# A change to a kernel

A Trainium2 kernel in raw Bass. Each change is traced through the code before it is run; then its result is given, and at the end why.

## The inputs

The reference program's inputs, by name, type and shape:

~~~text
x: float32 [3125, 256]
src: int32 [50000]
dst: int32 [50000]
L0_gnn_W1_l: float32 [256, 256]
L0_gnn_W1_r: float32 [256, 256]
L0_gnn_b1: float32 [256]
L0_gnn_W2_l: float32 [256, 256]
L0_gnn_W2_r: float32 [256, 256]
L0_gnn_b2: float32 [256]
L0_ffn_router_w: float32 [8, 256]
L0_ffn_w1: float32 [8, 256, 256]
L0_ffn_b1: float32 [8, 256]
L0_ffn_w2: float32 [8, 256, 256]
L0_ffn_b2: float32 [8, 256]
~~~

## The kernel

This version passes the check below. Parts that the changes do not touch are left out, as marked.

~~~python
from contextlib import ExitStack
import concourse.bass as bass
from concourse import mybir
F32 = mybir.dt.float32
F16 = mybir.dt.float16
I32 = mybir.dt.int32
U32 = mybir.dt.uint32
ALU = mybir.AluOpType
ACT = mybir.ActivationFunctionType
AX = mybir.AxisListType
RMAX = bass.bass_isa.ReduceOp.max
P = 128
EPS = 1e-5
EXPONENT_AT = 23
def build(nc, x, src, dst, w1l, w1r, b1, w2l, w2r, b2, router_w, ew1, eb1, ew2, eb2, out):
    N, D = x.shape
    E = src.shape[0]
    KD = D // P
    NT = -(-N // P)
    LAST = N - (NT - 1) * P
    WD = 4
    KEYS = NT * WD
    GW = 8
    HALF = 4
    TILE_GROUPS = P // (GW * WD)
    NW = -(-N // (GW * WD)) * GW
# ... lines 27 to 32 stand in the diff
    NCH = E // CHUNK
    ALL_COLS = 400
    ALL_ROWS = E // ALL_COLS
    AC = NT * P
    NE = router_w.shape[0]
    TOPK = 2
    BATCH = 4
# ... lines 40 to 52 left out
    with ExitStack() as ctx:
        def sb(name, shape, dt):
            return ctx.enter_context(nc.sbuf_tensor(name, shape, dt))
        def sem(name):
            return ctx.enter_context(nc.semaphore(name))
        bank = [ctx.enter_context(nc.psum_tensor(f"bank{i}", [P, 512], F32)) for i in range(4, 8)]
        counts_ps = ctx.enter_context(nc.psum_tensor("counts_ps", [P, 4, 512], F32))
# ... lines 60 to 69 left out
        b1b = sb("b1b", [P, D], F32)
        b2b = sb("b2b", [P, D], F32)
        ident = sb("ident", [P, P], F32)
        ones = sb("ones", [P, P], F32)
        one_h = sb("one_h", [P, 1], F16)
# ... lines 75 to 78 left out
        key_t = sb("key_t", [P, 2 * ALL_COLS], F16)
        lo_t = sb("lo_t", [P, 2 * ALL_COLS], F16)
        rows = sb("rows", [P, 4 * D], F32)
        xt, nrm, nrm_t, zi = (rows[:, k * D:(k + 1) * D] for k in range(4))
        zt = sb("zt", [P, D], F32)
        yo = sb("yo", [P, 2 * D], F16)
        stat = sb("stat", [P, 16], F32)
# ... lines 86 to 89 left out
        flag = sb("flag", [P, 16], F32)
# ... lines 91 to 99 left out
        zero_h = yo[0:ALL_ROWS, 0:P]
        window_at = stat[0:ALL_ROWS, 15:16]
        STEP = 4
        STEPS = ALL_COLS // STEP
        all_src = oh_src[0:ALL_ROWS, :, 0:STEP * P].rearrange("p s (c k) -> p s c k", c=STEP)
        all_key = oh_key[0:ALL_ROWS, :, 0:STEP * KEYS].rearrange("p s (c k) -> p s c k", c=STEP)
        all_iota = iota_4[0:ALL_ROWS, :, 0:1].rearrange("p k a -> p (k a)")
# ... lines 107 to 117 stand in the diff
        dchunk_f = early([CHUNK], F32, NCH)
        dnext = early([2], I32, NCH)
# ... lines 120 to 126 stand in the diff
        row_u = early([NG], U32, WPP)
        crow = early([NG, RUN], I32, WPP)
        cless = early([NG, RUN], F32, WPP)
        start_f = early([NG], F32, WPP)
        start_u = early([NG], U32, WPP)
        cnt_f = early([NG], F32, WPP)
        run_d = early([NG, RUN], I32, WPP)
        run_s = early([NG, RUN], I32, WPP)
        rel = early([NG, RUN], F32, WPP)
        valid = early([NG, RUN], F32, WPP)
        inside = early([NG, RUN], F32, WPP)
        blk_i = early([NG, RUN], I32, WPP)
        lo_i = early([NG, RUN], I32, WPP)
        key_f = early([NG, RUN], F32, WPP)
        key1 = early([NG, RUN], F32, WPP)
        lo1 = early([NG, RUN], F32, WPP)
        last_in = early([NG], F32, WPP)
        not_end = early([NG], F32, WPP)
        deg_eq = early([NT * P // WD, WD], F16, RUN)
# ... lines 146 to 173 left out
        both = later([BATCH, NE], F32)
        pairs_of = later([BATCH, NE], F32)
        before = later([BATCH + 1, NE], F32)
# ... lines 177 to 245 left out
        names = ["edges_in", "x_in", "w_in", "consts", "iota", "first_ge", "firsts", "chunk_ix", "chunk_in", "start_ix",
                 "run_in", "keys", "keys_tr", "keys_in", "onehot", "counted", "adj_in", "wsq", "wnorm", "wsum", "wroot",
                 "scaled", "var_in", "rstd_in", "normed", "nrm_tr", "nrm_t_in", "projected", "hi_in", "yz_in", "z_out",
# ... lines 249 to 260 stand in the diff
        sum_out_of = [sem(f"sum_out{q}") for q in range(RING)]
        yg_in = [sem(f"yg_in{q}") for q in range(RING)]
        ug_in = [sem(f"ug_in{q}") for q in range(RING)]
        block = ctx.enter_context(nc.Block())
        runs_src = src[0:E].rearrange("(p c) -> p c", c=RUN)
        runs_dst = dst[0:E].rearrange("(p c) -> p c", c=RUN)
        chunks = dst.rearrange("(p c) -> p c", c=CHUNK)
        runs_of_dst = dst.rearrange("(p c) -> p c", c=RUN)
        def tile_rows(ap, t):
            return ap[bass.ds(t * P, P), :]
        @block.sync
        def _(sp):
            sp.dma_start(dchunk, chunks).then_inc(S["edges_in"], 16)
            sp.dma_start(dnext[0:NCH - 1, 0:1], chunks[1:NCH, 0:1]).then_inc(S["edges_in"], 16)
            sp.dma_start(xt[:, :], x[0:P, :]).then_inc(S["x_in"], 16)
            for to, (l, r) in ((w, (w1l, w1r)), (w2_early, (w2l, w2r))):
                sp.dma_start(to[:, :, 0:D], l.rearrange("(k p) n -> p k n", p=P)).then_inc(S["w_in"], 16)
                sp.dma_start(to[:, :, D:2 * D], r.rearrange("(k p) n -> p k n", p=P)).then_inc(S["w_in"], 16)
            for b, v in ((b1b, b1), (b2b, b2)):
                sp.dma_start(b[:, :], v.rearrange("(a n) -> a n", a=1).to_broadcast((P, D))).then_inc(S["w_in"], 16)
            sp.wait_ge(S["normed"], 1)
            sp.dma_start(xt[:, :], x[P:2 * P, :]).then_inc(S["x_in"], 16)
# ... lines 283 to 294 stand in the diff
                sp.wait_ge(S["projected"], NT)
                sp.wait_ge(S["adj_in"], NGROUP)
                sp.dma_start(edge_i, dst.rearrange("(p c) -> p c", c=ALL_COLS)).then_inc(S["all_in"], 16)
                sp.wait_ge(S["all_free"], 1)
                sp.dma_start(edge_i, src.rearrange("(p c) -> p c", c=ALL_COLS)).then_inc(S["all_in"], 16)
                sp.wait_ge(S["all_done"], 1)
            sp.wait_ge(S["projected"], NT)
            sp.dma_start(w[:, :, 0:D], w2l.rearrange("(k p) n -> p k n", p=P)).then_inc(S["w_in"], 16)
            sp.dma_start(w[:, :, D:2 * D], w2r.rearrange("(k p) n -> p k n", p=P)).then_inc(S["w_in"], 16)
            sp.wait_ge(S["z_out"], 16 * NT)
            sp.dma_start(zi[:, :], z1_dram[0:P, :]).then_inc(S["z_in"], 16)
            with sp.Fori(0, NT - 1) as t:
                sp.wait_ge(S["h_in"], t + 1)
                sp.dma_start(zi[:, :], tile_rows(z1_dram, t + 1)).then_inc(S["z_in"], 16)
                sp.wait_ge(S["yz_in"], t + 1 + NT)
                sp.dma_start(tile_rows(z2_dram, t), zt[:, :]).then_inc(S["y2_out"], 16)
                sp.dma_start(tile_rows(y2_dram, t), yo[:, :]).then_inc(S["y2_out"], 16)
            sp.wait_ge(S["yz_in"], 2 * NT)
            sp.dma_start(z2_dram[(NT - 1) * P:, :], zt[:, :]).then_inc(S["y2_out"], 16)
            sp.dma_start(y2_dram[(NT - 1) * P:, :], yo[:, :]).then_inc(S["y2_out"], 16)
            sp.wait_ge(S["y2_out"], 32 * NT)
            y2v = y2_dram.rearrange("(t p) c -> p t c", p=P)
            for c in range(NQ):
                sp.dma_start(y[:, NT // NQ * c:NT // NQ * (c + 1), 0:2 * D], y2v[:, NT // NQ * c:NT // NQ * (c + 1), :]
                             ).then_inc(y2_in[c], 16)
                if c == 0:
                    sp.dma_start(zi[:, :], z2_dram[0:P, :]).then_inc(S["z_in"], 16)
                    sp.dma_start(xt[:, :], x[0:P, :]).then_inc(S["x_in"], 16)
# ... lines 323 to 325 left out
            def node_tile(t):
                sp.wait_ge(S["zx_taken"], t + 1)
                sp.dma_start(zi[:, :], tile_rows(z2_dram, t + 1)).then_inc(S["z_in"], 16)
                sp.dma_start(xt[:, :], tile_rows(x, t + 1)).then_inc(S["x_in"], 16)
# ... lines 330 to 333 left out
            with sp.Fori(0, NE) as e:
                node_tile(e + FREE_TILES)
                sp.wait_ge(S["agg"], NT + FREE_TILES)
                for to, w_e in ((ew1_sb, ew1), (ew2_sb, ew2)):
                    sp.dma_start(to[:, bass.ds(e, 1), :].rearrange("p a (k n) -> p (a k) n", n=D),
                                 w_e[bass.ds(e, 1), :, :].rearrange("a (k p) n -> p (a k) n", p=P)
                                 ).then_inc(S["ew_in"], 16)
                for n, b_e in enumerate((eb1, eb2)):
                    sp.dma_start(ew(eb_sb, e, n), b_e[bass.ds(e, 1), :].to_broadcast((P, D))).then_inc(S["ew_in"], 16)
# ... lines 343 to 346 left out
            sp.dma_start(xt[0:LAST, :], x[(NT - 1) * P:N, :]).then_inc(S["x_in"], 16)
# ... lines 348 to 350 left out
            sp.wait_ge(S["table"], 1)
            sp.wait_ge(S["zeros"], 1)
            for e in range(NE):
                end = sp.value_load(end_i[0:1, e:e + 1], min_val=e * REGION, max_val=e * REGION + N)
                sp.dma_start(xs_dram[bass.ds(end, P), :], zero_t[:, 0, :]).then_inc(S["padded"], 16)
            end = sp.value_load(ends_i[0:1, 0:1], min_val=MIN_TILES * P, max_val=YS_TILES * P)
            sp.dma_start(ys_dram[bass.ds(end, SPARE * P), :].rearrange("(t p) n -> p t n", p=P), zero_t
                         ).then_inc(S["padded"], 16)
            sp.wait_ge(S["padded"], 16 * (NE + 1))
# ... lines 360 to 362 left out
            def load_pair(i):
                for h in range(2):
                    row = sp.value_load(tab_ri[0:1, bass.ds(i * 2 + h, 1)], min_val=0, max_val=NE * REGION - P)
                    sp.dma_start(xe[h], xs_dram[bass.ds(row, P), :]).then_inc(xe_in[h], 16)
            load_pair(0)
            sp.wait_ge(S["xe_tr"], 1)
            load_pair(1)
            with sp.Fori(0, pairs) as i:
                sp.wait_ge(S["xe_tr"], i + 2)
# ... lines 372 to 392 left out
        def _(pool):
            g = nc.gpsimd
            g.iota(wstart, [[WD, NW]], base=0, channel_multiplier=0).then_inc(S["iota"], 1)
            g.iota(wlo_i, [[WD * WPP, NG]], base=0, channel_multiplier=WD).then_inc(S["iota"], 1)
            g.iota(iota_4[:, :, :], [[1, P], [0, HALF]], base=1, channel_multiplier=0,
                   allow_small_or_imprecise_dtypes=True).then_inc(S["iota"], 1)
            pool.wait_ge(S["consts"], 1)
# ... lines 400 to 419 stand in the diff
            g.iota(iota_j, [[1, NTAB]], base=0, channel_multiplier=0).then_inc(S["iota"], 1)
            pool.wait_ge(S["tri_in"], 1)
            g.affine_select(out=node[:, NB * BATCH - 1:], in_=node[:, NB * BATCH - 1:], compare_op=ALU.is_ge, fill=0.0,
# ... lines 423 to 425 left out
            def root(t):
                pool.wait_ge(S["var_in"], t + NT + 1)
                g.tensor_tensor(stat[:, 8:9], stat[:, 9:10], stat[:, 10:11], ALU.pow).then_inc(S["rstd_in"], 1)
            def scatter(i, s, rows=P, first=False):
                pool.wait_ge(S["slots"], i * 2 + (s // BATCH + 1))
                pool.sem_inc(S["pool_held"], 1)
# ... lines 432 to 452 left out
            pool.wait_ge(S["table"], 1)
            pool.wait_ge(S["padded"], 16 * (NE + 1))
            pairs = pool.value_load(npair_i[0:1, 0:1], min_val=MIN_PAIRS, max_val=(MAX_TILES + 1) // 2)
            with pool.Fori(0, pairs) as i:
                for h in range(2):
                    pool.wait_ge(S["ye_in"], i * 2 + h + 3)
                    pool.dma_start(ys_dram[bass.ds((i * 2 + h) * P, P), :], ye[h]).then_inc(ye_out[h], 16)
            for h in range(2):
                pool.wait_ge(ye_out[h], pairs * 16)
            def gather(t, s):
                pool.wait_ge(S["gix_in"], t + 1)
                pool.sem_inc(S["pool_held"], 1)
# ... lines 465 to 493 left out
        def group_keep(act, group, slot):
            act.wait_ge(S["counted"], group + 1)
            nc.scalar.activation(
# ... lines 497 to 499 left out
                ACT.Copy).then_inc(S["adj_in"], 1)
        PER3 = 56
        @block.vector
        def _(dve):
# ... lines 504 to 506 left out
            def link(ins):
                count[0] += 1
                ins.then_inc(chain, 1)
                dve.wait_ge(chain, base[0] + count[0])
            v.memset(ident[:, :], 0.0).then_inc(S["consts"], 1)
            v.memset(one_h[:, :], 1.0)
            v.memset(ones[:, :], 1.0).then_inc(S["consts"], 1)
# ... lines 514 to 519 left out
            for j in range(FIRSTS):
                last = v.tensor_scalar(below[:, j, :], wstart, dchunk_f[:, j * RUN:j * RUN + 1], None, ALU.is_gt)
            last.then_inc(S["first_ge"], 1)
            v.tensor_copy(wlo, wlo_i)
            v.tensor_tensor(flag[0:NCH - 1, 1:2], dchunk_f[0:NCH - 1, CHUNK - 1:CHUNK], dnext_f[0:NCH - 1, 0:1],
                            ALU.is_gt)
            link(v.tensor_tensor(falls[:, 0:CHUNK - 1], dchunk_f[:, 0:CHUNK - 1], dchunk_f[:, 1:CHUNK], ALU.is_gt))
            v.tensor_reduce(flag[0:NCH, 0:1], falls[:, 0:CHUNK - 1], AX.X, ALU.max)
# ... lines 528 to 545 stand in the diff
            v.tensor_reduce(scl[:, 3:4], bank[1][:, 0:D], AX.X, ALU.max)
            v.tensor_reduce(scl[:, 4:5], b1sq, AX.X, ALU.add).then_inc(S["wsum"], 1)
            dve.wait_ge(S["wroot"], 1)
            root = scl[:, 8:13]
            link(v.tensor_scalar(scl[:, 5:6], root[:, 1:2], root[:, 2:3], float(D) ** 0.5, ALU.add, ALU.mult))
            link(v.tensor_scalar(scl[:, 5:6], scl[:, 5:6], root[:, 4:5], root[:, 3:4], ALU.add, ALU.mult))
            link(v.tensor_scalar(scl[:, 4:5], root[:, 0:1], float(D) ** 0.5, None, ALU.mult))
            link(v.tensor_scalar(scl[:, 4:6], scl[:, 4:6], 1e-30, None, ALU.max))
            link(v.tensor_scalar(scl_i[:, 0:2], scl[:, 4:6].bitcast(I32), EXPONENT_AT, None, ALU.logical_shift_right))
            link(v.tensor_scalar(scl_i[:, 2:4], scl_i[:, 0:2], -1.0, 268.0, ALU.mult, ALU.add))
# ... lines 556 to 605 stand in the diff
            s1 = scl_i[:, 8:9].bitcast(F32)
# ... lines 607 to 617 stand in the diff
                    if first and q < 2:
# ... lines 619 to 632 stand in the diff
                base[0] = (t - 2) * per
                phase1(t)
                assert count[0] - start == per
            base[0] = 0
            count[0] += per * (NT - 4)
            dve.wait_ge(S["nrm_tr"], NT - 1)
# ... lines 639 to 645 stand in the diff
            dve.wait_ge(S["flag_out"], 1)
            with dve.If(dve.value_load(flag_i[0:1, 0:1], min_val=0, max_val=1) == 1):
                n = [0]
                def then(ins, at=0):
                    n[0] += 1
                    ins.then_inc(S["all_keys"], 1)
                    dve.wait_ge(S["all_keys"], at + n[0])
                dve.wait_ge(S["projected"], NT)
                dve.wait_ge(S["z_out"], 16 * NT)
# ... lines 655 to 664 left out
                with dve.Fori(0, NW) as wi:
                    at, links = wi * 5, n[0]
# ... lines 667 to 674 left out
                    dve.sem_inc(S["held"], 1)
# ... lines 676 to 685 left out
                dve.wait_ge(S["all_degrees"], NT)
            dve.wait_ge(S["deg_counted"], 1)
# ... lines 688 to 690 left out
            def phase2(t, s):
                dve.wait_ge(S["agg"], t + 1)
                dve.wait_ge(S["z_in"], 16 * (t + 1))
                d = rdeg1[:, bass.ds(t, 1)]
                link(v.scalar_tensor_tensor(zi[:, :], counts_ps[:, s, 0:D], d, zi[:, :], ALU.mult, ALU.add))
                dve.wait_ge(S["nrm_tr"], t + NT)
                v.scalar_tensor_tensor(nrm[:, :], counts_ps[:, s, D:2 * D], d, zi[:, :], ALU.mult, ALU.add
                                       ).then_inc(S["h_in"], 1)
            def phase2_split(t, first=False):
                if first:
# ... lines 701 to 707 stand in the diff
            phase2(2, 0)
            phase2_split(1)
            per = 2
# ... lines 711 to 721 left out
            dve.wait_ge(S["projected"], 2 * NT)
# ... lines 723 to 731 left out
            def x2_and_norm(t, s, k, alone=False):
# ... lines 733 to 736 left out
                v.tensor_tensor(zt[:, :], zi[:, :], xt[:, :], ALU.add).then_inc(S["zx_taken"], 1)
# ... lines 738 to 745 left out
                dve.sem_inc(S["held"], 1)
                link(v.bn_aggr(stat[:, 6:8], stat[:, 0:6]))
                v.tensor_scalar(stat[:, 9:10], stat[:, 7:8], EPS, None, ALU.add).then_inc(S["var_in"], 1)
                dve.wait_ge(S["tok_free"], t + 1)
                dve.wait_ge(S["rstd_in"], t + 1 + NT)
                v.tensor_scalar(tok[k], zt[:, :], stat[:, 6:7], stat[:, 8:9], ALU.subtract, ALU.mult
                                ).then_inc(S["normed"], 1)
                dve.wait_ge(S["normed"], t + 1 + NT)
                if not alone:
                    dve.wait_ge(S["u_out"], t * 16)
                v.tensor_tensor(uo, zt[:, :], tok[k], ALU.add).then_inc(S["u_ready"], 1)
            def each(a, n):
                return a.rearrange("p (t a) -> p t a", a=1).to_broadcast((P, a.shape[1], n))
            def choose(j):
# ... lines 760 to 763 left out
                dve.sem_inc(S["held"], 1)
# ... lines 765 to 855 left out
            v.tensor_scalar(npair_i[:, 0:1], npair_i[:, 1:2], 1, None, ALU.logical_shift_right).then_inc(S["table"], 1)
# ... lines 857 to 864 left out
            dve.wait_ge(S["ew_in"], 16 * 4 * NE)
            dve.wait_ge(S["table"], 1)
# ... lines 867 to 870 left out
            def hidden(i, es):
                for h in range(2):
                    dve.wait_ge(S["hid"], i * 2 + h + 1)
                    v.tensor_tensor(hb[h], counts_ps[:, 2 + h, 0:D], ew(eb_sb, es[h], 0), ALU.add
                                    ).then_inc(S["hb_in"], 1)
            def result(i, es, first=False):
                for h in range(2):
# ... lines 878 to 880 left out
                    v.tensor_tensor(ye[h], bank[2 + h][:, 0:D], ew(eb_sb, es[h], 1), ALU.add).then_inc(S["ye_in"], 1)
# ... lines 882 to 888 left out
            def indices(t, s):
                link(v.tensor_copy(gix[:, s, :], slots_y[:, bass.ds(t + AHEAD, 1), :].rearrange("p a k -> p (a k)")))
                v.memset(stat[:, 14:15], 0.0).then_inc(S["gix_in"], 1)
            def combine(t, s, turn, more=True, first=False):
# ... lines 893 to 896 left out
                for k in range(TOPK):
                    ins = v.scalar_tensor_tensor(og[:, s, :], yg[:, s * TOPK + k, :],
# ... lines 899 to 902 left out
                ins.then_inc(S["og_in"], 1)
# ... lines 904 to 920 left out
        @block.tensor
        def _(pe):
            te = nc.tensor
            pe.wait_ge(S["consts"], 2)
# ... lines 925 to 931 stand in the diff
            for q, b in zip(wsq, (bank[3], bank[1])):
# ... lines 933 to 947 stand in the diff
                                 deg_eq[:, t * P // WD:(t + 1) * P // WD, :].rearrange("p w d -> p (w d)"),
                                 one_h[0:RUN, :], start=True, stop=True)
            last.then_inc(S["deg_counted"], 1)
            def transposes(t):
# ... lines 952 to 969 stand in the diff
                else:
                    pe.wait_ge(S["adj_in"], group - 1)
                group_counts(pe, group, slot)
            def phase1(t, first=False, groups=TILE_GROUPS):
                for q in range(groups):
                    counts(t * TILE_GROUPS + q, q % 2, first and q < 2)
                    if q == 1:
                        pe.wait_ge(S["normed"], t + 1)
                        if not first:
# ... lines 979 to 987 stand in the diff
            phase1(NT - 1, groups=NGROUP - (NT - 1) * TILE_GROUPS)
            def aggregate(t, s, mid=None, at=NT // 3, mid2=None, ready=None):
                for b in range(NT):
                    if ready is not None:
                        ready(b)
                    if mid is not None and b == at:
                        mid()
                    if mid2 is not None and b == NT // 4 * 3:
# ... lines 996 to 1010 left out
            with pe.If(pe.value_load(flag_i[0:1, 0:1], min_val=0, max_val=1) == 1):
                pe.wait_ge(S["adj_in"], NGROUP)
                pe.sem_inc(S["all_counted"], 2)
                with pe.Fori(0, NW) as wi:
# ... lines 1015 to 1024 left out
                    te.matmul(counts_ps[:, 0, 0:KEYS], zero_h, all_iota[:, 0:KEYS], start=False, stop=True
                              ).then_inc(S["all_window"], 1)
                pe.wait_ge(S["all_kept"], NW + 1)
                with pe.Fori(0, NT) as t:
                    for b in range(NT):
                        last = te.matmul(bank[2][:, bass.ds(t, 1)], adj[:, b, bass.ds(t * P, P)], one_h[:, :],
                                         start=(b == 0), stop=(b == NT - 1))
                    last.then_inc(S["all_degrees"], 1)
# ... lines 1033 to 1038 stand in the diff
            with pe.Fori(1, NT // 2) as i:
                for q in range(2):
                    phase2(i * 2 + (q + 1), (q + 1) % 2)
            pe.wait_ge(S["h_in"], NT)
            pe.wait_ge(S["nrm_t_in"], 2 * NT - 1)
            transposes(2 * NT - 1)
            project(2 * NT - 1)
            def route(t, k, step, read=None):
                if step == 0:
                    pe.wait_ge(S["normed"], t + 1 + NT)
# ... lines 1049 to 1051 left out
                    last.then_inc(S["nrm_tr"], 1)
                if step == 1:
                    q = (k + AHEAD) % BATCH
                    pe.wait_ge(S["nrm_t_in"], t + 1 + 2 * NT)
                    if q == 0:
                        pe.wait_ge(S["logits_in"], read)
# ... lines 1058 to 1073 left out
            pe.wait_ge(S["rw_in"], 16 * KD)
            pe.wait_ge(S["iota"], 8)
            with pe.Fori(0, (NT - 1) // RING8) as i:
                for r in range(1, RING8 + 1):
                    pe.wait_ge(S["sums_free"], i * RING8 + r)
                    read = i * 2 + (r + 2) // BATCH
# ... lines 1080 to 1087 left out
            def turn_rows(i):
                for h in range(2):
                    pe.wait_ge(xe_in[h], i * 16 + 16)
                    for k in range(KD):
                        last = te.transpose(counts_ps[:, h, k * P:(k + 1) * P], xe[h][:, k * P:(k + 1) * P], ident[:, :])
                last.then_inc(S["xe_tr"], 1)
            pe.wait_ge(S["table"], 1)
            pairs = pe.value_load(npair_i[0:1, 0:1], min_val=MIN_PAIRS, max_val=(MAX_TILES + 1) // 2)
            turn_rows(0)
            pe.wait_ge(S["ew_in"], 16 * 4 * NE)
# ... lines 1098 to 1100 left out
            def hidden(i, es):
                for h in range(2):
                    pe.wait_ge(S["xe_t_in"], i * 2 + h + 1)
# ... lines 1104 to 1106 left out
                    last.then_inc(S["hid"], 1)
            def turn_hidden(i):
                for h in range(2):
                    pe.wait_ge(S["ge_in"], i * 2 + h + 1)
                    for k in range(KD):
                        last = te.transpose(bank[h][:, k * P:(k + 1) * P], ge[h][:, k * P:(k + 1) * P], ident[:, :])
                    last.then_inc(S["ge_tr"], 1)
# ... lines 1114 to 1132 left out
        def _(act):
# ... lines 1134 to 1137 left out
            act.wait_ge(S["deg_counted"], 1)
            def turn(t, func):
                act.wait_ge(S["nrm_tr"], t + 1)
                act.wait_ge(S["projected"], t)
                a.activation(nrm_t[:, :], bank[0][:, 0:D], func).then_inc(S["nrm_t_in"], 1)
            def high(t, to, scale):
                act.wait_ge(S["projected"], t + 1)
                a.activation(to, bank[1][:, 0:D], ACT.Copy, scale=scale).then_inc(S["hi_in"], 1)
# ... lines 1146 to 1151 stand in the diff
                            a.activation(nrm_t[:, :], bank[0][:, 0:D], ACT.Copy).then_inc(S["nrm_t_in"], 1)
                        else:
                            turn(t, ACT.Copy)
# ... lines 1155 to 1160 stand in the diff
            phase1(NT - 1, groups=NGROUP - (NT - 1) * TILE_GROUPS)
            act.wait_ge(S["flag_out"], 1)
            with act.If(act.value_load(flag_i[0:1, 0:1], min_val=0, max_val=1) == 1):
                act.sem_inc(S["all_kept"], 1)
                with act.Fori(0, NW) as wi:
                    act.wait_ge(S["all_window"], wi + 1)
                    a.activation(adj[:, :, bass.ds(wi * WD, WD)],
                                 counts_ps[:, 0, 0:KEYS].rearrange("p (b d) -> p b d", d=WD), ACT.Copy
                                 ).then_inc(S["all_kept"], 1)
                act.wait_ge(S["all_kept"], NW + 1)
                act.sem_inc(S["all_done"], 1)
# ... lines 1172 to 1179 left out
            def phase3(t):
                act.wait_ge(S["nrm_tr"], t + 1 + 2 * NT)
                a.activation(nrm_t[:, :], bank[0][:, 0:D], ACT.Copy).then_inc(S["nrm_t_in"], 1)
# ... lines 1183 to 1193 left out
            act.wait_ge(S["table"], 1)
            pairs = act.value_load(npair_i[0:1, 0:1], min_val=MIN_PAIRS, max_val=(MAX_TILES + 1) // 2)
            def turn_rows():
                for h in range(2):
                    a.activation(xe_t[h], counts_ps[:, h, 0:D], ACT.Copy).then_inc(S["xe_t_in"], 1)
            a.activation(scl[:, 14:15], scl[:, 8:9], ACT.Gelu)
            def gelu(i):
                for h in range(2):
                    act.wait_ge(S["hb_in"], i * 2 + h + 1)
                    a.activation(ge[h], hb[h], ACT.Gelu).then_inc(S["ge_in"], 1)
            act.wait_ge(S["xe_tr"], 1)
            turn_rows()
            gelu(0)
            act.wait_ge(S["xe_tr"], 2)
            turn_rows()
            with act.Fori(0, pairs) as i:
                for h in range(2):
                    act.wait_ge(S["ge_tr"], i * 2 + h + 1)
                    a.activation(ge_t[h], bank[h][:, 0:D], ACT.Copy).then_inc(S["ge_t_in"], 1)
                gelu(i + 1)
                act.wait_ge(S["xe_tr"], i + 3)
# ... lines 1215 to 1233 left out
~~~

## The check

Each version is built for the chip and then run in the instruction-level simulator with its race detector on. The run must end, and the outputs must be finite and agree with the reference within bounds. A version can fail by a data race, a semaphore race, a deadlock, NaN or inf, wrong values, a read of memory that it has not written, or a refusal by the build. The simulator fills memory that was never written with NaN and refuses most reads of bytes that still belong to an earlier tile. The race detector takes semaphore waits and drains, with what follows from them, as order. Queue order serves between TensorE's matmuls and transposes, except in the row-tile case below; on another engine it does not order a compute instruction's write after an earlier compute instruction's read, whatever the distance. It also counts as data races, when nothing orders them, two engines on one PSUM bank and 32-partition quadrant, reads included; two matmuls from different row tiles of one tiling mode into one bank and quadrant; and two Pool instructions in which different Q7 cores both read or both write the same 16 partitions, the cores being counted from each operand's start partition. A wait on an engine's compute instruction covers its earlier compute instructions. Most reads of SBUF or PSUM bytes last written under another tensor's name are refused, padding included.

## Change 1, to the kernel above

~~~diff
--- before.py
+++ after.py
@@ -27,6 +27,7 @@
     NGROUP = NW // GW
     WPP = 112
     NG = NW // WPP
+    PARTS = ((0, 4), (4, NG))
     RUN = 125
     FIRSTS = 4
     CHUNK = FIRSTS * RUN
@@ -107,11 +108,11 @@
         used = [0]
         adj_flat = adj[:, :, :].rearrange("p b c -> p (b c)")
         def early(shape, dt, parts=P):
-            n = 1
+            n = 1 if dt is F16 else 2
             for d in shape:
                 n *= d
-            a = adj_flat[0:parts, used[0]:used[0] + 2 * n].bitcast(dt)
-            used[0] += 2 * n
+            a = adj_flat[0:parts, used[0]:used[0] + n].bitcast(dt)
+            used[0] += n + n % 2
             assert used[0] <= NT * AC - AC
             return a.rearrange("p (a b) -> p a b", b=shape[1]) if len(shape) == 2 else a
         dchunk = early([CHUNK], I32, NCH)
@@ -120,7 +121,7 @@
         dnext_f = early([2], F32, NCH)
         falls = early([CHUNK], F32, NCH)
         wstart = early([NW], I32, NCH)
-        below = early([FIRSTS, NW], F32, NCH)
+        below = early([FIRSTS, NW], F16, NCH)
         wlo_i = early([NG], I32, WPP)
         wlo = early([NG], F32, WPP)
         row_f = early([NG], F32, WPP)
@@ -249,12 +250,14 @@
                  "agg", "z_in", "h_in", "y2_out", "zx_taken", "sums_free", "logits_in", "tok_free", "node_in", "pad_ok", "flag_in", "flag_all",
                  "tri_in", "rw_in", "u_ready", "u_out", "logits", "top", "expd", "masks", "prefix", "slots",
                  "flag_out", "all_in", "all_free", "all_keys", "all_onehot", "all_counted", "all_open", "all_window", "all_kept",
-                 "all_done", "deg_eq", "deg_counted", "all_degrees", "held", "pool_held", "table", "padded", "zeros", "ew_in", "xe_in", "xe_tr", "xe_t_in", "hid", "hb_in", "ge_in", "ge_tr",
+                 "all_done", "deg_eq", "deg_counted", "all_degrees", "held", "pool_held", "pool_step", "z1_in", "table", "padded", "zeros", "ew_in", "xe_in", "xe_tr", "xe_t_in", "hid", "hb_in", "ge_in", "ge_tr",
                  "ge_t_in", "ye_ps", "ye_in", "ye_out", "gix_in", "yg_in", "ug_in", "og_in", "og_out"]
         S = {n: sem(n) for n in names}
         NQ = 5
         y2_in = [sem(f"y2_in{c}") for c in range(NQ)]
         chain = sem("dve_chain")
+        chunk_in = [sem(f"chunk_in{q}") for q in range(2)]
+        run_in = [sem(f"run_in{q}") for q in range(2)]
         scattered = [sem(f"scattered{q}") for q in range(2)]
         xe_in = [sem(f"xe_in{h}") for h in range(2)]
         ye_out = [sem(f"ye_out{h}") for h in range(2)]
@@ -283,12 +286,12 @@
             with sp.Fori(1, NT - 2) as t:
                 sp.wait_ge(S["normed"], t + 1)
                 sp.dma_start(xt[:, :], tile_rows(x, t + 1)).then_inc(S["x_in"], 16)
-                sp.wait_ge(S["yz_in"], t)
+                sp.wait_ge(S["z1_in"], t)
                 sp.dma_start(tile_rows(z1_dram, t - 1), zt[:, :]).then_inc(S["z_out"], 16)
             sp.wait_ge(S["pad_ok"], 1)
             sp.dma_start(xt[0:LAST, :], x[(NT - 1) * P:N, :]).then_inc(S["x_in"], 16)
             for t in range(NT - 3, NT):
-                sp.wait_ge(S["yz_in"], t + 1)
+                sp.wait_ge(S["z1_in"], t + 1)
                 sp.dma_start(z1_dram[t * P:(t + 1) * P, :], zt[:, :]).then_inc(S["z_out"], 16)
             sp.wait_ge(S["flag_out"], 1)
             with sp.If(sp.value_load(flag_i[0:1, 0:1], min_val=0, max_val=1) == 1):
@@ -400,20 +403,24 @@
             g.affine_select(out=ident[:, :], in_=ident[:, :], compare_op=ALU.not_equal, fill=1.0, base=0,
                             pattern=[[-1, P]], channel_multiplier=1).then_inc(S["iota"], 1)
             pool.wait_ge(S["chunk_ix"], 1)
-            for k in range(NG):
-                g.indirect_dma_start(crow[:, k, :], None, runs_of_dst,
-                                     bass.IndirectOffsetOnAxis(ap=row_u[:, k:k + 1], axis=0)
-                                     ).then_inc(S["chunk_in"], 16)
-            pool.wait_ge(S["start_ix"], 1)
-            for k in range(NG):
-                for r, v in ((run_d, runs_dst), (run_s, runs_src)):
-                    g.indirect_dma_start(r[:, k, :], None, v,
-                                         bass.IndirectOffsetOnAxis(ap=start_u[:, k:k + 1], axis=1)
-                                         ).then_inc(S["run_in"], 16)
+            for part, (lo, hi) in enumerate(PARTS):
+                for k in range(lo, hi):
+                    g.indirect_dma_start(crow[:, k, :], None, runs_of_dst,
+                                         bass.IndirectOffsetOnAxis(ap=row_u[:, k:k + 1], axis=0)
+                                         ).then_inc(chunk_in[part], 16)
+            for part, (lo, hi) in enumerate(PARTS):
+                pool.wait_ge(S["start_ix"], part + 1)
+                for k in range(lo, hi):
+                    for r, v in ((run_d, runs_dst), (run_s, runs_src)):
+                        g.indirect_dma_start(r[:, k, :], None, v,
+                                             bass.IndirectOffsetOnAxis(ap=start_u[:, k:k + 1], axis=1)
+                                             ).then_inc(run_in[part], 16)
             with pool.Fori(0, NT) as t:
                 pool.wait_ge(S["var_in"], t + 1)
-                g.tensor_tensor(stat[:, 8:9], stat[:, 9:10], stat[:, 10:11], ALU.pow).then_inc(S["rstd_in"], 1)
-            pool.wait_ge(S["flag_in"], 1)
+                g.tensor_tensor(stat[:, 8:9], stat[:, 9:10], stat[:, 10:11], ALU.pow).then_inc(S["pool_step"], 1)
+                pool.wait_ge(S["pool_step"], t + 1)
+                g.tensor_tensor(stat[:, 13:14], stat[:, 8:9], stat[:, 12:13], ALU.mult).then_inc(S["rstd_in"], 1)
+            pool.wait_ge(S["flag_in"], len(PARTS))
             g.partition_all_reduce(flag_all[:, :], flag[:, :], P, RMAX).then_inc(S["flag_all"], 1)
             pool.wait_ge(S["agg"], 1)
             g.iota(iota_ei, [[1, NE]], base=0, channel_multiplier=0).then_inc(S["iota"], 1)
@@ -528,18 +535,20 @@
             dve.wait_ge(S["firsts"], 1)
             link(v.tensor_scalar(row_f, bank[2][0:WPP, 0:NG], -1.0, 0.0, ALU.add, ALU.max))
             v.tensor_copy(row_u, row_f).then_inc(S["chunk_ix"], 1)
+            for part, (lo, hi) in enumerate(PARTS):
+                dve.wait_ge(chunk_in[part], 16 * (hi - lo))
+                for k in range(lo, hi):
+                    ins = v.tensor_scalar(cless[:, k, :], crow[:, k, :], wlo[:, k:k + 1], None, ALU.is_lt)
+                link(ins)
+                link(v.tensor_reduce(cnt_f[:, lo:hi], cless[:, lo:hi, :], AX.X, ALU.add))
+                link(v.scalar_tensor_tensor(start_f[:, lo:hi], row_f[:, lo:hi], float(RUN), cnt_f[:, lo:hi],
+                                            ALU.mult, ALU.add))
+                link(v.tensor_scalar(start_f[:, lo:hi], start_f[:, lo:hi], float(E - RUN), None, ALU.min))
+                v.tensor_copy(start_u[:, lo:hi], start_f[:, lo:hi]).then_inc(S["start_ix"], 1)
             dve.wait_ge(S["w_in"], 96)
             v.tensor_tensor(b1sq, b1b[:, :], b1b[:, :], ALU.mult)
             for q, a in zip(wsq, (w[:, :, :], w2_early)):
                 v.tensor_tensor(q, a, a, ALU.mult).then_inc(S["wsq"], 1)
-            dve.wait_ge(S["chunk_in"], 16 * NG)
-            for k in range(NG):
-                ins = v.tensor_scalar(cless[:, k, :], crow[:, k, :], wlo[:, k:k + 1], None, ALU.is_lt)
-            link(ins)
-            link(v.tensor_reduce(cnt_f, cless, AX.X, ALU.add))
-            link(v.scalar_tensor_tensor(start_f, row_f, float(RUN), cnt_f, ALU.mult, ALU.add))
-            link(v.tensor_scalar(start_f, start_f, float(E - RUN), None, ALU.min))
-            v.tensor_copy(start_u, start_f).then_inc(S["start_ix"], 1)
             dve.wait_ge(S["wnorm"], 2)
             v.tensor_reduce(scl[:, 0:1], bank[3][:, 0:D], AX.X, ALU.max)
             v.tensor_reduce(scl[:, 1:3], bank[3][:, :].rearrange("p (s n) -> p s n", s=2), AX.X, ALU.add)
@@ -556,50 +565,47 @@
             link(v.tensor_scalar(scl_i[:, 4:6], scl_i[:, 2:4], -1.0, 254.0, ALU.mult, ALU.add))
             v.tensor_scalar(scl_i[:, 8:10], scl_i[:, 2:4], EXPONENT_AT, None, ALU.logical_shift_left)
             link(v.tensor_scalar(scl_i[:, 10:12], scl_i[:, 4:6], EXPONENT_AT, None, ALU.logical_shift_left))
-            dve.wait_ge(S["run_in"], 32 * NG)
-            for k in range(NG):
-                v.tensor_scalar(rel[:, k, :], run_d[:, k, :], wlo[:, k:k + 1], None, ALU.subtract)
-            v.tensor_scalar(blk_i, run_s, P.bit_length() - 1, None, ALU.logical_shift_right)
-            link(v.tensor_scalar(lo_i, run_s, P - 1, None, ALU.bitwise_and))
-            v.tensor_scalar(inside, rel, 0.0, None, ALU.is_ge)
-            v.tensor_scalar(lo1, lo_i, 1.0, None, ALU.add)
-            link(v.scalar_tensor_tensor(key_f, blk_i, float(WD), rel, ALU.mult, ALU.add))
-            link(v.scalar_tensor_tensor(valid, rel, float(WD), inside, ALU.is_lt, ALU.mult))
-            v.scalar_tensor_tensor(key1, key_f, 1.0, valid, ALU.add, ALU.mult).then_inc(S["keys"], 1)
+            v.memset(deg_eq[:, NW:, :], 0.0)
             link(v.tensor_scalar(not_end, start_f, float(E - RUN), None, ALU.is_lt))
-            v.scalar_tensor_tensor(flag[0:WPP, 2:2 + NG], rel[:, :, RUN - 1:RUN].rearrange("p g a -> p (g a)"), float(WD),
-                                   not_end, ALU.is_lt, ALU.mult).then_inc(S["flag_in"], 1)
-            dve.wait_ge(S["flag_in"], 1)
-            dve.wait_ge(S["keys_tr"], 1)
-            v.memset(deg_eq[:, NW:, :], 0.0)
-            for b in range(2):
+            for part, (lo, hi) in enumerate(PARTS):
+                dve.wait_ge(run_in[part], 32 * (hi - lo))
+                for k in range(lo, hi):
+                    v.tensor_scalar(rel[:, k, :], run_d[:, k, :], wlo[:, k:k + 1], None, ALU.subtract)
+                g_ = slice(lo, hi)
+                v.tensor_scalar(blk_i[:, g_], run_s[:, g_], P.bit_length() - 1, None, ALU.logical_shift_right)
+                link(v.tensor_scalar(lo_i[:, g_], run_s[:, g_], P - 1, None, ALU.bitwise_and))
+                v.tensor_scalar(inside[:, g_], rel[:, g_], 0.0, None, ALU.is_ge)
+                v.tensor_scalar(lo1[:, g_], lo_i[:, g_], 1.0, None, ALU.add)
+                link(v.scalar_tensor_tensor(key_f[:, g_], blk_i[:, g_], float(WD), rel[:, g_], ALU.mult, ALU.add))
+                link(v.scalar_tensor_tensor(valid[:, g_], rel[:, g_], float(WD), inside[:, g_], ALU.is_lt, ALU.mult))
+                v.scalar_tensor_tensor(key1[:, g_], key_f[:, g_], 1.0, valid[:, g_], ALU.add, ALU.mult
+                                       ).then_inc(S["keys"], 1)
+                v.scalar_tensor_tensor(flag[0:WPP, 2 + lo:2 + hi], rel[:, g_, RUN - 1:RUN].rearrange("p g a -> p (g a)"),
+                                       float(WD), not_end[:, g_], ALU.is_lt, ALU.mult).then_inc(S["flag_in"], 1)
+            for part, (lo, hi) in enumerate(PARTS):
+                m, at = (hi - lo) * WPP, lo * WPP
+                dve.wait_ge(S["keys_tr"], part + 1)
+                v.tensor_copy(key_t[0:RUN, at:at + m], counts_ps[0:RUN, part, 0:m])
+                v.tensor_copy(lo_t[0:RUN, at:at + m], counts_ps[0:RUN, 2 + part, 0:m])
                 for d in range(WD):
-                    last = v.tensor_scalar(deg_eq[:, HALF * WPP * b:min(HALF * WPP * (b + 1), NW), d:d + 1]
-                                           .rearrange("p w a -> p (w a)"),
-                                           bank[b][0:RUN, 0:min(HALF, NG - HALF * b) * WPP], float(d), None, ALU.is_equal)
+                    last = v.tensor_scalar(deg_eq[:, at:at + m, d:d + 1].rearrange("p w a -> p (w a)"),
+                                           bank[part][0:RUN, 0:m], float(d), None, ALU.is_equal)
             last.then_inc(S["deg_eq"], 1)
-            for b in range(2):
-                m = min(HALF, NG - HALF * b) * WPP
-                v.tensor_copy(key_t[0:RUN, HALF * WPP * b:HALF * WPP * b + m], counts_ps[0:RUN, b, 0:m])
-                last = v.tensor_copy(lo_t[0:RUN, HALF * WPP * b:HALF * WPP * b + m], counts_ps[0:RUN, 2 + b, 0:m])
-            link(last)
+            dve.wait_ge(S["deg_eq"], 1)
             v.memset(stat[:, 11:12], 0.0).then_inc(S["scaled"], 1)
             def stats(t):
                 dve.wait_ge(S["x_in"], 16 * (t + 1))
                 link(v.bn_stats(stat[:, 0:6], xt[:, :]))
                 dve.sem_inc(S["held"], 1)
                 link(v.bn_aggr(stat[:, 6:8], stat[:, 0:6]))
+                v.tensor_scalar(stat[:, 12:13], stat[:, 6:7], -1.0, None, ALU.mult)
                 v.tensor_scalar(stat[:, 9:10], stat[:, 7:8], EPS, None, ALU.add).then_inc(S["var_in"], 1)
-            def normalise(t, read):
-                dve.wait_ge(S["rstd_in"], t + 1)
-                if read:
-                    dve.wait_ge(S["nrm_tr"], t)
-                v.tensor_scalar(nrm[:, :], xt[:, :], stat[:, 6:7], stat[:, 8:9], ALU.subtract, ALU.mult
-                                ).then_inc(S["normed"], 1)
-            def split_y(t, out_, bias, scale):
+            def split_y(t, out_, scale, bias=None):
                 dve.wait_ge(S["hi_in"], t + 1)
-                v.scalar_tensor_tensor(out_[0], bank[1][:, 0:D], scale, out_[1], ALU.mult, ALU.subtract)
-                v.tensor_tensor(zt[:, :], bank[1][:, D:2 * D], bias, ALU.add).then_inc(S["yz_in"], 1)
+                last = v.scalar_tensor_tensor(out_[0], bank[1][:, 0:D], scale, out_[1], ALU.mult, ALU.subtract)
+                if bias is not None:
+                    last = v.tensor_tensor(zt[:, :], bank[1][:, D:2 * D], bias, ALU.add)
+                last.then_inc(S["yz_in"], 1)
             def yrow(t):
                 return (y[:, bass.ds(t, 1), 0:D].rearrange("p a n -> p (a n)"),
                         y[:, bass.ds(t, 1), D:2 * D].rearrange("p a n -> p (a n)"))
@@ -607,11 +613,7 @@
             s2 = scl_i[:, 9:10].bitcast(F32)
             i1 = scl_i[:, 10:11].bitcast(F32)
             i2 = scl_i[:, 11:12].bitcast(F32)
-            def phase1_split(t, first=False):
-                if not first:
-                    dve.wait_ge(S["z_out"], 16 * t)
-                split_y(t, yrow(t), b1b[:, :], s1)
-            def phase1(t, first=False, groups=TILE_GROUPS, second=False):
+            def phase1(t, first=False, groups=TILE_GROUPS):
                 stats(t)
                 for q in range(groups):
                     group = t * TILE_GROUPS + q
@@ -619,14 +621,12 @@
                         group_onehots_now(group, q % 2)
                     else:
                         group_onehots(dve, group, q % 2)
-                    if q == 0:
-                        normalise(t, not first)
                     if q == 1 and not first:
-                        phase1_split(t - 1, second)
+                        split_y(t - 1, yrow(t - 1), s1)
             phase1(0, True)
             dve.wait_ge(S["deg_counted"], 1)
             v.memset(adj[:, :, NW * WD:AC], 0.0)
-            phase1(1, second=True)
+            phase1(1)
             per = 2
             with dve.Fori(2, NT - 1) as t:
                 start = count[0]
@@ -639,7 +639,7 @@
             link(v.memset(xt[:, :], 0.0))
             v.memset(stat[:, 11:12], 0.0).then_inc(S["pad_ok"], 1)
             phase1(NT - 1, groups=NGROUP - (NT - 1) * TILE_GROUPS)
-            phase1_split(NT - 1)
+            split_y(NT - 1, yrow(NT - 1), s1)
             dve.wait_ge(S["flag_all"], 1)
             link(v.tensor_reduce(flag_all[:, 15:16], flag_all[:, 0:2 + NG], AX.X, ALU.max))
             v.tensor_copy(flag_i[:, 0:1], flag_all[:, 15:16]).then_inc(S["flag_out"], 1)
@@ -701,7 +701,7 @@
                     dve.wait_ge(S["z_out"], 16 * NT)
                 else:
                     dve.wait_ge(S["y2_out"], 32 * t)
-                split_y(t + NT, (yo[:, 0:D], yo[:, D:2 * D]), b2b[:, :], s2)
+                split_y(t + NT, (yo[:, 0:D], yo[:, D:2 * D]), s2, b2b[:, :])
             phase2(0, 0)
             phase2(1, 1)
             phase2_split(0, True)
@@ -925,7 +925,7 @@
             pe.wait_ge(S["first_ge"], 1)
             for k in range(NG):
                 for j in range(FIRSTS):
-                    last = te.matmul(bank[2][0:WPP, k:k + 1], below[:, j, k * WPP:(k + 1) * WPP], ones[0:NCH, 0:1],
+                    last = te.matmul(bank[2][0:WPP, k:k + 1], below[:, j, k * WPP:(k + 1) * WPP], one_h[0:NCH, :],
                                      start=(j == 0), stop=(j == FIRSTS - 1))
             last.then_inc(S["firsts"], 1)
             pe.wait_ge(S["wsq"], 2)
@@ -933,15 +933,15 @@
                 for k in range(KD):
                     last = te.matmul(b[:, :], ones[:, :], q[:, k, :], start=(k == 0), stop=(k == KD - 1))
                 last.then_inc(S["wnorm"], 1)
-            pe.wait_ge(S["keys"], 1)
             pe.wait_ge(S["iota"], 4)
             pe.wait_ge(S["wsum"], 1)
-            for to, a in ((bank, rel), ((counts_ps[:, 0], counts_ps[:, 1]), key1),
-                          ((counts_ps[:, 2], counts_ps[:, 3]), lo1)):
-                for k in range(NG):
-                    last = te.transpose(to[k // HALF][0:RUN, k % HALF * WPP:(k % HALF + 1) * WPP], a[:, k, :],
-                                        ident[0:WPP, 0:WPP])
-            last.then_inc(S["keys_tr"], 1)
+            for part, (lo, hi) in enumerate(PARTS):
+                pe.wait_ge(S["keys"], part + 1)
+                for to, a in ((bank[part], rel), (counts_ps[:, part], key1), (counts_ps[:, 2 + part], lo1)):
+                    for k in range(lo, hi):
+                        last = te.transpose(to[0:RUN, (k - lo) * WPP:(k - lo + 1) * WPP], a[:, k, :],
+                                            ident[0:WPP, 0:WPP])
+                last.then_inc(S["keys_tr"], 1)
             pe.wait_ge(S["deg_eq"], 1)
             for t in range(NT):
                 last = te.matmul(bank[2][:, t:t + 1],
@@ -952,18 +952,22 @@
                 for k in range(KD):
                     last = te.transpose(bank[0][:, k * P:(k + 1) * P], nrm[:, k * P:(k + 1) * P], ident[:, :])
                 last.then_inc(S["nrm_tr"], 1)
-            def project_half(t, k, first=False):
+            def project_half(t, k, first=False, bias=False):
                 if k == 0:
                     pe.wait_ge(S["nrm_t_in"], t + 1)
                     if not first:
                         pe.wait_ge(S["yz_in"], t)
+                        if bias:
+                            pe.wait_ge(S["z1_in"], t)
                 last = te.matmul(bank[1][:, :], nrm_t[:, k * P:(k + 1) * P], w[:, k, :],
-                                 start=(k == 0), stop=(k == KD - 1))
+                                 start=(k == 0), stop=(k == KD - 1 and not bias))
                 if k == KD - 1:
+                    if bias:
+                        last = te.matmul(bank[1][:, D:2 * D], ones[0:1, :], b1b[0:1, :], start=False, stop=True)
                     last.then_inc(S["projected"], 1)
-            def project(t):
+            def project(t, bias=False):
                 for k in range(KD):
-                    project_half(t, k)
+                    project_half(t, k, False, bias)
             def counts(group, slot, fresh):
                 if fresh:
                     pe.wait_ge(S["scaled"], 1)
@@ -979,9 +983,9 @@
                             pe.wait_ge(S["nrm_t_in"], t)
                         transposes(t)
                     if q >= 2:
-                        project_half(t, q - 2, first)
+                        project_half(t, q - 2, first, True)
                 if groups == 2:
-                    project(t)
+                    project(t, True)
             phase1(0, True)
             with pe.Fori(1, NT - 1) as t:
                 phase1(t)
@@ -1033,6 +1037,7 @@
             pe.wait_ge(S["w_in"], 128)
             pe.wait_ge(S["adj_in"], NGROUP)
             pe.wait_ge(S["yz_in"], NT)
+            pe.wait_ge(S["z1_in"], NT)
             phase2(0, 0, True, True)
             phase2(1, 1, True)
             phase2(2, 0)
@@ -1146,6 +1151,12 @@
             def phase1(t, first=False, groups=TILE_GROUPS):
                 for q in range(groups):
                     group_keep(act, t * TILE_GROUPS + q, q % 2)
+                    if q == 0:
+                        act.wait_ge(S["rstd_in"], t + 1)
+                        if not first:
+                            act.wait_ge(S["nrm_tr"], t)
+                        a.activation(nrm[:, :], xt[:, :], ACT.Identity, bias=stat[:, 13:14], scale=stat[:, 8:9]
+                                     ).then_inc(S["normed"], 1)
                     if q == 1:
                         if first:
                             act.wait_ge(S["nrm_tr"], 1)
@@ -1155,6 +1166,9 @@
                     if q == groups - 1:
                         high(t, y[:, bass.ds(t, 1), D:2 * D].rearrange("p a n -> p (a n)"),
                              scl_i[:, 8:9].bitcast(F32))
+                        if not first:
+                            act.wait_ge(S["z_out"], 16 * t)
+                        a.activation(zt[:, :], bank[1][:, D:2 * D], ACT.Copy).then_inc(S["z1_in"], 1)
             phase1(0, True)
             with act.Fori(1, NT - 1) as t:
                 phase1(t)
~~~

### Trace

1. Hunks in order.
 - `PARTS = ((0, 4), (4, NG))` added.
 - `early` packs F16 at 2 bytes per element; `below` becomes F16.
 - Semaphores `pool_step`, `z1_in`, `chunk_in[2]`, `run_in[2]` added.
 - SP's z1 stores wait on `z1_in` in place of `yz_in`.
 - Pool: gathers split by part; a second Pool op writes `stat[:, 13:14]`; `flag_in` awaited at 2.
 - DVE: start indices, keys, flags and degree compares split by part; `stats` writes `stat[:, 12:13]`; `normalise` removed; `split_y` writes `zt` only when a bias is given.
 - PE: `one_h` for the firsts; transposes by part; a K=1 bias matmul into `bank[1][:, D:2D]`; waits on `z1_in`.
 - ACT: normalises `xt` into `nrm`, and copies `bank[1][:, D:2D]` to `zt` with `z1_in`.

2. Packing. Does an odd F16 size misalign the next F32? `used[0] += n + n % 2` keeps the offset even in 2-byte units, so 4-byte aligned. `below` is 0 or 1, exact in F16, and `one_h[0:NCH, :]` is F16 as well. `one_h` is memset between the two `consts` increments, and PE waits for `consts` at 2. The sum accumulates in fp32 PSUM. Closed.

3. Gathers. Part 0 puts 16*4 = 64 on `chunk_in[0]`, and DVE waits for 16*(4-0) = 64. The run gathers give 2*16*4 = 128, and DVE waits 32*4 = 128. Part 1 has its own semaphores, so an early completion from it cannot fill part 0's count. `start_ix` reaches 1 and 2, matching `part + 1`. The full counts are awaited. Closed.

4. Keys. PE part 0 writes bank[0], counts_ps 0 and 2; part 1 writes bank[1], counts_ps 1 and 3. DVE reads part 0 after `keys_tr` 1 while PE may be writing part 1: the banks are disjoint. Each part has at most 4*112 = 448 columns, inside 512. `wsum` covers DVE's earlier read of bank[1] and bank[3]. `flag_in` gets two increments, and Pool waits for 2. The `deg_eq` memset covers `NW:`, disjoint from the compares. `dve.wait_ge(S["deg_eq"], 1)` covers the earlier copies of `key_t` and `lo_t` before `scaled`. Closed.

5. Statistics. Who writes `stat` 12 before Pool reads it? DVE writes it just ahead of `var_in`, whose increment covers its earlier ops. Pool writes 8, waits on `pool_step` t+1, then writes 13 and increments `rstd_in`; ACT waits for that. Can DVE's `stats(t+1)` or Pool's next write overtake ACT's read of tile t? `stats(t+1)` waits `x_in` 16*(t+2), and SP issues that load only after `normed` t+1, which ACT's read increments. For the last tile DVE first waits `nrm_tr` NT-1, which follows the normalisation. Closed. `scale*x + bias` with bias = -mean*rstd is the same value as before.

6. `nrm`. ACT writes tile t after `nrm_tr` t, so the former transposes are done; PE waits `normed` t+1. Closed.

7. Bias matmul. Both operands sit on partition 0, K=1. DVE waited `w_in` 96 before `wsq`, and PE waits on `wsq` 2, so `b1b` is present. The bank-wide matmul with start=True has set the bits, so start=False adds b1 to columns D:2D. It is the last instruction of the group and carries `projected`. Closed.

8. `zt`. ACT writes tile t after `z_out` 16*t; SP stores it after `z1_in` t+1. Does the tail hang? ACT tile NT-2 needs `z_out` 16*(NT-2), so SP must pass `pad_ok`. DVE gives that after `nrm_tr` NT-1, which needs only tile NT-2's normalisation and transposes, earlier in ACT's order than this copy. No cycle. DVE's later `zt` writes wait `z_out` 16*NT.

9. Who reads bank[1] after a projection? ACT at the last group of tile t runs `high`, which reads `bank[1][:, 0:D]` and increments `hi_in` to t+1. It then waits `z_out` 16*t (nothing when first) and runs `a.activation(zt[:, :], bank[1][:, D:2 * D], ACT.Copy)`. DVE runs `split_y(t)` in phase1(t+1) at q == 1: `dve.wait_ge(S["hi_in"], t + 1)`, then a `scalar_tensor_tensor` on `bank[1][:, 0:D]`. `hi_in` covers `high`, but the new copy comes after it. Both operands cover partitions 0-127 of one 2 KiB bank: [P, 512] F32 with D = 256. The Trainium skill's PSUM page says ScalarE and VectorE reads of one bank and quadrant collide even at disjoint columns.

10. Does some other wait order the pair? For t=0, ACT's order is keep of group 3, `high(0)`, copy (z1_in 1), keep of group 4. DVE before `split_y(0)` does `stats(1)` and onehots for groups 4 and 5. `stats(1)` leans on `x_in` 32, hence `normed` 1, far before the copy. The body of `group_onehots` is left out. Its strongest conceivable wait on PE counts before group 5's onehots exist is `counted` 5. PE's count of group 4 waits `adj_in` 3 by `pe.wait_ge(S["adj_in"], group - 1)`, so it needs only group 2 kept, before the copy. A wait that covered the copy would need `adj_in` 5 or `z1_in`; `z1_in` is new and its printed waiters are SP and PE only. `deg_counted`, awaited after phase1(0), comes from PE before any tile.

11. The reverse order, the copy after `split_y(t)`: ACT waits only `z_out` 16*t, stores of tiles up to t-1, now driven by `z1_in`, and never `yz_in` t+1. A middle trip such as t=5 is the same: `z_out` 80 against `yz_in` 6. At the end, `split_y(NT - 1)` follows phase1 directly with only `hi_in` NT. PE's waits on `yz_in` and `z1_in` protect its next write, not the two readers from each other.

12. In the passing code ACT's last read of the bank for a tile was `high`, and DVE's two reads followed `hi_in`; moving the z half to ACT after that increment removes the hand-over. The pair is unordered in every tile, and in the first the waiting DVE is woken by the very increment that precedes the copy. Other places close. The forecast is a PSUM bank conflict between ACT and DVE on bank[1], counted as a data race.

Verdict before the run: it fails with a data race (chance of passing: 5 in 100).

### Result

The version failed with a data race.

~~~text
PsumBankConflict: PSUM bank conflict (core 0): DVE READ(bank5) and the earlier Activation READ(bank5) both use PSUM bank 1, partitions 0-31, and nothing orders them: the earlier instruction is Activation instruction #9 and engine DVE is only synchronized with Activation instructions through #8.
Prior Instruction I-5687 : ACT Activation out=[dt.float32@zt_set:[[256, 128], [1, 256]]] in=[dt.float32@bank5_set+256:[[512, 128], [1, 256]], 0, 1, 0] func=ActivationFunctionType.Copy  update:S[z1_in]++1
Current Instruction I-1224 : DVE TensorScalarPtr wait:S[hi_in]>=1 out=[dt.float16@y_set:[[12800, 128], [1, 256]]] in=[dt.float32@bank5_set:[[512, 128], [1, 256]], dt.float32@scl_i_set+8:[[16, 128], [1, 1]], dt.float16@y_set+256:[[12800, 128], [1, 256]]] op0=AluOpType.mult reverse0=False op1=AluOpType.subtract reverse1=False apply_transpose=False is_tensor_scalar_addr=False is_scalar_tensor_tensor=True is_tensor_tensor_scan=False negate_second_output=False  update:S[yz_in]++1
~~~

## Trying a fix

Steps 9 to 12 found this. The prior I-5687 is ACT's copy into `zt` (Activation #9, updating `z1_in`); the current I-1224 is `split_y(0)`, released by `hi_in` >= 1, which covers ACT only through #8. The repair must make DVE's phase-1 read wait for `z1_in` of its tile.

~~~diff
--- before.py
+++ after.py
@@ -603,4 +603,6 @@
             def split_y(t, out_, scale, bias=None):
                 dve.wait_ge(S["hi_in"], t + 1)
+                if bias is None:
+                    dve.wait_ge(S["z1_in"], t + 1)
                 last = v.scalar_tensor_tensor(out_[0], bank[1][:, 0:D], scale, out_[1], ALU.mult, ALU.subtract)
                 if bias is not None:
~~~

Every phase-1 `split_y(t)` now follows ACT's copy of tile t, and the next projection already waits for both. Phase 2 passes a bias and has no such copy, so it keeps `hi_in` alone. The new risk is a cycle: the copy needs `z_out` 16*t, whose SP stores need only earlier `z1_in`, `normed` and, near the end, `pad_ok`, which DVE gives before `split_y(NT - 2)`. None closes. A fault hidden behind this one, such as the K=1 matmul, remains possible. Chance of passing: 87 in 100.

The patched version passed the check.

The pass confirms that `z1_in` orders each phase-1 `split_y` after ACT's copy, and that no cycle or hidden fault stops this check; the patched version was not run on a chip. The patch cures the fault and keeps the whole change. The try's "must" is too strong: any order between the two reads would do, for example ACT's copy placed after its `projected` wait and before `high`, so that `hi_in` covers it. It gives up overlap: DVE's read now also waits behind the copy's `z_out` wait. The `hi_in` wait becomes redundant in phase 1, since `z1_in` follows `high` on ACT.

## Why change 1 failed

Two reads by different engines of one PSUM bank and quadrant conflict, even at disjoint columns. The check's rules and the Trainium skill's PSUM page say so. Before the change DVE read both halves itself, after ACT's only read of the projected bank. The page measured such reads raising `PSUM_COLLISION` and mostly returning wrong data, so a chip would be harmed whenever the two overlap. No chip run is shown.

The trace in hindsight. The forecast was right, by the right cause. Step 9 decided it, and steps 10 and 11 then looked for another order. Step 10 is false in "A wait that covered the copy would need `adj_in` 5 or `z1_in`": `normed` 2, issued by ACT after the copy, or `z_out` 16, issued after `z1_in` 1, would also cover it. No printed DVE line before `split_y(0)` waits for either, so the finding stands. Step 10 also rested on the left-out body of `group_onehots`, assuming a bound of `counted` 5; the message settles for tile 0 that nothing there orders DVE past the increment of `high`. Step 5's "is the same value as before" holds in exact arithmetic only: `scale*x + bias` can round differently from subtract then multiply, and what the pass shows is agreement within the check's bounds. Steps 9 and 11 hold.

To carry over. When part of a PSUM evacuation moves to another engine, check that the two engines' accesses to one bank and quadrant stay ordered, for example by a wait on an increment from that engine's last access there or from a later compute instruction of it. Disjoint columns and two plain reads do not excuse a missing wait.
